# A change to a kernel

A Trainium2 kernel in raw Bass. Each change is traced through the code before it is run; then its result is given, and at the end why.

## The inputs

From the reference program:

~~~python
kernel_name = 'mk_adj_resnorm_d2_adj_r2_2b12ed'
_drawn_inputs = setup_inputs
def setup_inputs(seed: int=0):
    np.random.seed(seed)
    _w = jnp.asarray
    def _rec_inputs():
        import jax
        import jax.numpy as jnp
        _gk = jax.random.key(seed)
        x = -0.000929 + 1 * jax.random.normal(jax.random.fold_in(_gk, 1), (2048, 128), jnp.float32)
        _w = (1.0 + jnp.arange(2048, dtype=jnp.float32)) ** (-0.5)
        _w = _w / _w.mean()
        _pij = jnp.clip(0.000976562 * _w[:, None] * _w[None, :], 0.0, 1.0)
        _a = jax.random.uniform(jax.random.fold_in(_gk, 2), (2048, 2048)) < _pij
        _a = jnp.logical_or(_a, jnp.eye(2048, dtype=bool))
        _af = _a.astype(jnp.float32)
        _af = _af * jax.random.uniform(jax.random.fold_in(_gk, 3), (2048, 2048), jnp.float32, 0.05, 1)
        adj = _af
        return (x, adj)
    x, adj = _rec_inputs()
    def _L0_gnn_setup():
        import jax, jax.numpy as jnp
        import numpy as np
        N = 4096
        D = 128
        key = jax.random.key(seed)
        kx, ka, kw1, kw2 = jax.random.split(key, 4)
        x = jax.random.normal(kx, (N, D), dtype=jnp.float32)
        A = jax.random.uniform(ka, (N, N), dtype=jnp.float32)
        s = 0.05
        W1 = jax.random.normal(kw1, (D, D), dtype=jnp.float32) * s
        b1 = jnp.zeros((D,), dtype=jnp.float32)
        W2 = jax.random.normal(kw2, (D, D), dtype=jnp.float32) * s
        b2 = jnp.zeros((D,), dtype=jnp.float32)
        return {'x': x, 'A': A, 'W1': W1, 'b1': b1, 'W2': W2, 'b2': b2}
    _L0_gnn_all = _L0_gnn_setup()
    _L0_gnn_in = {k: v for k, v in _L0_gnn_all.items() if k in ('W1', 'b1', 'W2', 'b2')}
    del _L0_gnn_all
    def _L1_gnn_setup():
        import jax, jax.numpy as jnp
        import numpy as np
        N = 4096
        F_IN = 128
        FILTERS = 128
        EDGE_PROB = 0.004
        key = jax.random.key(seed)
        k_x, k_a, k_w1, k_w2, k_w3 = jax.random.split(key, 5)
        x = jax.random.normal(k_x, (N, F_IN), dtype=jnp.float32)
        A = (jax.random.uniform(k_a, (N, N)) < EDGE_PROB).astype(jnp.float32)
        scale = 1.0 / np.sqrt(F_IN)
        W1 = jax.random.normal(k_w1, (F_IN, FILTERS), dtype=jnp.float32) * scale
        W2 = jax.random.normal(k_w2, (F_IN, FILTERS), dtype=jnp.float32) * scale
        W3 = jax.random.normal(k_w3, (F_IN, FILTERS), dtype=jnp.float32) * scale
        return {'x': x, 'A': A, 'W1': W1, 'W2': W2, 'W3': W3}
    _L1_gnn_all = _L1_gnn_setup()
    _L1_gnn_in = {k: v for k, v in _L1_gnn_all.items() if k in ('W1', 'W2', 'W3')}
    del _L1_gnn_all
    return {'x': x, 'adj': adj, 'L0_gnn_W1': _L0_gnn_in['W1'], 'L0_gnn_b1': _L0_gnn_in['b1'], 'L0_gnn_W2': _L0_gnn_in['W2'], 'L0_gnn_b2': _L0_gnn_in['b2'], 'L1_gnn_W1': _L1_gnn_in['W1'], 'L1_gnn_W2': _L1_gnn_in['W2'], 'L1_gnn_W3': _L1_gnn_in['W3']}
def setup_inputs(seed=0):
    import zlib
    import numpy as np
    out = dict(_drawn_inputs(seed))
    spreads = {'L0_gnn_b1': (0.0, 0.1), 'L0_gnn_b2': (0.0, 0.1)}
    factors = {}
    for name, (base, spread) in spreads.items():
        noise = np.random.default_rng([zlib.crc32(name.encode()), seed]).standard_normal(out[name].shape)
        drawn = base * np.exp(spread * noise) if base else spread * noise
        out[name] = jnp.asarray(drawn.astype(out[name].dtype))
    for name, factor in factors.items():
        out[name] = (out[name] * factor).astype(out[name].dtype)
    return out
~~~

## The kernel

This version passes the check below.

~~~python
from contextlib import ExitStack
import concourse.bass as bass
from concourse import mybir
P = 128
N = 2048
D = 128
TILES = N // P
CHUNK = 512
CHUNKS = N // CHUNK
TPC = CHUNK // P
GROUPS = 4
STREAMED = TILES // GROUPS - 1
BLOCKS = GROUPS * STREAMED
RING = 4
HOPS = 5
NORMED = (1, 4)
WEIGHTED = (0, 2, 3, 4)
TURNED = (1, 2, 3)
POST_AT = 2
ACT_STEPS = {
    0: {2: ["evacuate"], 6: ["operand"]},
    1: {4: ["evacuate"], 10: ["operand"]},
    2: {4: ["evacuate"], 6: ["operand"]},
    3: {4: ["evacuate"], 6: ["operand"]},
    4: {4: ["evacuate"]},
}
DVE_STEPS = {
    0: {6: ["operand"]},
    1: {6: ["residual", "stats", "moments"], 8: ["apply"], 10: ["operand"]},
    2: {6: ["operand"], 7: ["products"]},
    3: {6: ["operand"], 7: ["products"]},
    4: {6: ["products"], 7: ["stats"], 8: ["moments"], 9: ["apply"]},
}
NORM_STEPS = 4
EPS = 1e-5
assert BLOCKS % RING == 0 and TPC == GROUPS == CHUNKS
F32 = mybir.dt.float32
F32R = mybir.dt.float32r
ALU = mybir.AluOpType
ACT = mybir.ActivationFunctionType
W1, W2, V1, V2, V3, B1, B2 = 0, D, 2 * D, 3 * D, 4 * D, 5 * D, 5 * D + 1
PARAMS = 5 * D + 2
def graph_layers(nc: bass.Bass, a_t, x_t, x_rows, params, out_rows):
    with ExitStack() as ctx:
        def sb(name, shape, dt=F32):
            return ctx.enter_context(nc.sbuf_tensor(name, shape, dt))
        def psum(name, shape, dt=F32):
            return ctx.enter_context(nc.psum_tensor(name, shape, dt))
        def sem(name):
            return ctx.enter_context(nc.semaphore(name))
        adj = sb("adj", [P, CHUNKS, BLOCKS, CHUNK])
        resident_high = sb("resident_high", [P, CHUNKS, GROUPS, CHUNK], F32R)
        resident_low = sb("resident_low", [P, CHUNKS, GROUPS, CHUNK], F32R)
        ring_high = sb("ring_high", [P, RING, CHUNK], F32R)
        ring_low = sb("ring_low", [P, RING, CHUNK], F32R)
        operand_high = sb("operand_high", [P, 2, TILES, D], F32R)
        operand_low = sb("operand_low", [P, 2, TILES, D], F32R)
        nodes = sb("nodes", [P, TILES, D])
        par = sb("par", [P, PARAMS])
        ident = sb("ident", [P, P])
        chunk_t = sb("chunk_t", [P, CHUNK])
        stats = sb("stats", [P, TPC, 6])
        moments = sb("moments", [P, TPC, 2])
        variance = sb("variance", [P, TPC])
        exponent = sb("exponent", [P, TPC])
        rstd = sb("rstd", [P, TPC])
        xt = nodes[:].rearrange("p t d -> p (t d)")
        staged = nodes[:].rearrange("p (j t) d -> p j (t d)", j=GROUPS)
        sums = psum("sums", [P, CHUNKS, CHUNK])
        turned = psum("turned", [P, TPC, D])
        weighted = psum("weighted", [P, TPC, D])
        first_banks = [sums[:, 1, :], sums[:, 2, :], sums[:, 3, :], turned[:].rearrange("p t d -> p (t d)")]
        adj_in = [sem(f"adj_in{n}") for n in range(BLOCKS)]
        staged_in = [sem(f"staged_in{j}") for j in range(GROUPS)]
        x_t_in = [sem(f"x_t_in{g}") for g in range(CHUNKS)]
        weights_in = sem("weights_in")
        x_in = sem("x_in")
        params_in = sem("params_in")
        ident_zero = sem("ident_zero")
        ident_ready = sem("ident_ready")
        high_ready = sem("high_ready")
        low_ready = sem("low_ready")
        block_used = sem("block_used")
        resident_high_ready = sem("resident_high_ready")
        resident_low_ready = sem("resident_low_ready")
        first_multiplied = sem("first_multiplied")
        chunk_summed = sem("chunk_summed")
        chunk_evacuated = sem("chunk_evacuated")
        post_multiplied = sem("post_multiplied")
        operand_high_ready = sem("operand_high_ready")
        taken_over = sem("taken_over")
        residual_added = sem("residual_added")
        norm_step = sem("norm_step")
        exponent_ready = sem("exponent_ready")
        rstd_ready = sem("rstd_ready")
        out_stored = sem("out_stored")
        block = ctx.enter_context(nc.Block())
        @block.sync
        def _(sp):
            def load_streamed(c, n):
                k = n // STREAMED * (STREAMED + 1) + n % STREAMED
                sp.dma_start(adj[:, c, n, :], a_t[c, :, k, :]).then_inc(adj_in[n], 16)
            def load_staged(c, j):
                sp.dma_start(staged[:, j, :], a_t[c, :, j * (STREAMED + 1) + STREAMED, :]).then_inc(staged_in[j], 16)
            sp.dma_start(par[:, W1:W1 + D], params[:, W1:W1 + D]).then_inc(weights_in, 16)
            for g in range(CHUNKS):
                part = slice(g * CHUNK, (g + 1) * CHUNK)
                sp.dma_start(xt[:, part], x_t[:, part]).then_inc(x_t_in[g], 16)
            for n in range(BLOCKS):
                load_streamed(0, n)
                if n % STREAMED == STREAMED - 1:
                    sp.wait_ge(first_multiplied, n // STREAMED + 1)
                    load_staged(0, n // STREAMED)
            sp.dma_start(par[:, W2:], params[:, W2:]).then_inc(params_in, 16)
            for c in range(1, CHUNKS):
                for n in range(BLOCKS):
                    sp.wait_ge(adj_in[n], 16 * c)
                    load_streamed(c, n)
                    if n % STREAMED == STREAMED - 1:
                        sp.wait_ge(resident_low_ready, (c - 1) * GROUPS + n // STREAMED + 1)
                        load_staged(c, n // STREAMED)
            sp.wait_ge(resident_low_ready, CHUNKS * GROUPS)
            sp.dma_start(nodes[:], x_rows).then_inc(x_in, 16)
            for c in range(CHUNKS):
                sp.wait_ge(norm_step, (CHUNKS + c + 1) * NORM_STEPS)
                sp.dma_start(out_rows[:, c * TPC:(c + 1) * TPC, :],
                             nodes[:, c * TPC:(c + 1) * TPC, :]).then_inc(out_stored, 16)
            sp.wait_ge(out_stored, 16 * CHUNKS)
        @block.gpsimd
        def _(pool):
            nc.gpsimd.memset(ident[:], 0.0).then_inc(ident_zero, 1)
            pool.wait_ge(ident_zero, 1)
            nc.gpsimd.affine_select(out=ident[:], in_=ident[:], compare_op=ALU.not_equal, fill=1.0, base=0,
                                    pattern=[[-1, P]], channel_multiplier=1).then_inc(ident_ready, 1)
            nc.gpsimd.memset(exponent[:], -0.5).then_inc(exponent_ready, 1)
            pool.wait_ge(exponent_ready, 1)
            with pool.Fori(0, len(NORMED) * CHUNKS) as n:
                pool.wait_ge(norm_step, n * NORM_STEPS + 3)
                nc.gpsimd.tensor_tensor(rstd[:], variance[:], exponent[:], ALU.pow).then_inc(rstd_ready, 1)
        @block.tensor
        def _(pe):
            def post(hop, c):
                g = hop * CHUNKS + c
                pe.wait_ge(chunk_evacuated, g + 1)
                pe.wait_ge(taken_over, CHUNKS + g)
                for t in range(TPC):
                    tile = chunk_t[:, t * P:(t + 1) * P]
                    if hop in TURNED:
                        last = nc.tensor.transpose(turned[:, t, :], tile, ident[:])
                    if hop in WEIGHTED:
                        w = {0: W2, 2: V1, 3: V2, 4: V3}[hop]
                        last = nc.tensor.matmul(weighted[:, t, :], tile, par[:, w:w + D], start=True, stop=True)
                last.then_inc(post_multiplied, 1)
            def first_product(g):
                pe.wait_ge(x_t_in[g], 16)
                for t in range(TPC):
                    k = g * TPC + t
                    last = nc.tensor.matmul(first_banks[g][:, t * D:(t + 1) * D], xt[:, k * P:(k + 1) * P],
                                            par[:, W1:W1 + D], start=True, stop=True)
                last.then_inc(first_multiplied, 1)
            def chunk(hop, c, before):
                g = hop * CHUNKS + c
                for k in range(TILES):
                    j, i = k // (STREAMED + 1), k % (STREAMED + 1)
                    if isinstance(c, int) and i == 0:
                        pe.wait_ge(taken_over, hop * CHUNKS + j + 1)
                    if k == POST_AT and before:
                        post(*before)
                    y_high, y_low = operand_high[:, hop % 2, k, :], operand_low[:, hop % 2, k, :]
                    out = sums[:, c, :]
                    if i < STREAMED:
                        n = j * STREAMED + i
                        a_high, a_low = ring_high[:, n % RING, :], ring_low[:, n % RING, :]
                        pe.wait_ge(high_ready, g * BLOCKS + n + 1)
                    else:
                        a_high, a_low = resident_high[:, c, j, :], resident_low[:, c, j, :]
                        if hop == 0:
                            pe.wait_ge(resident_high_ready, c * GROUPS + j + 1)
                    nc.tensor.matmul(out, y_high, a_high, start=(k == 0), stop=False)
                    nc.tensor.matmul(out, y_low, a_high, start=False, stop=False)
                    if i < STREAMED:
                        pe.wait_ge(low_ready, g * BLOCKS + n + 1)
                    elif hop == 0:
                        pe.wait_ge(resident_low_ready, c * GROUPS + j + 1)
                    last = nc.tensor.matmul(out, y_high, a_low, start=False, stop=(k == TILES - 1))
                    if i < STREAMED:
                        last.then_inc(block_used, 1)
                last.then_inc(chunk_summed, 1)
            pe.wait_ge(weights_in, 16)
            for g in range(CHUNKS):
                first_product(g)
            pe.wait_ge(ident_ready, 1)
            for hop in range(HOPS):
                chunk(hop, 0, (hop - 1, CHUNKS - 1) if hop else None)
                with pe.Fori(1, CHUNKS) as c:
                    chunk(hop, c, (hop, c - 1))
            post(HOPS - 1, CHUNKS - 1)
        @block.scalar
        def _(act):
            def evacuate(hop, c):
                if hop == 0:
                    act.wait_ge(params_in, 16)
                act.wait_ge(chunk_summed, hop * CHUNKS + c + 1)
                if hop <= 1:
                    b = (B1, B2)[hop]
                    nc.scalar.activation(chunk_t[:], sums[:, c, :], ACT.Relu, bias=par[:, b:b + 1]
                                         ).then_inc(chunk_evacuated, 1)
                else:
                    nc.scalar.activation(chunk_t[:], sums[:, c, :], ACT.Copy).then_inc(chunk_evacuated, 1)
            def post_step(n, hop, c):
                for step in ACT_STEPS[hop].get(n, ()):
                    if step == "evacuate":
                        evacuate(hop, c)
                    else:
                        operand_tiles(hop, c)
            def operand_tiles(hop, c):
                if hop == 1:
                    act.wait_ge(norm_step, (c + 1) * NORM_STEPS)
                    source = nodes[:, bass.ts(c, TPC), :]
                else:
                    act.wait_ge(post_multiplied, hop * CHUNKS + c + 1)
                    source = weighted[:] if hop == 0 else turned[:]
                nc.scalar.activation(operand_high[:, (hop + 1) % 2, bass.ts(c, TPC), :], source, ACT.Copy
                                     ).then_inc(operand_high_ready, 1)
            def first_tiles(g):
                act.wait_ge(first_multiplied, g + 1)
                nc.scalar.activation(operand_high[:, 0, g * TPC:(g + 1) * TPC, :], first_banks[g], ACT.Copy
                                     ).then_inc(operand_high_ready, 1)
            def chunk(hop, c, before):
                g = hop * CHUNKS + c
                for n in range(BLOCKS):
                    if before:
                        post_step(n, *before)
                    j, i = n // STREAMED, n % STREAMED
                    if hop == 0:
                        if i == 0 and not before:
                            first_tiles(j)
                        act.wait_ge(adj_in[n], 16 * c + 16)
                    if before or n >= RING:
                        act.wait_ge(block_used, g * BLOCKS + n - RING + 1)
                    nc.scalar.activation(ring_high[:, n % RING, :], adj[:, c, n, :], ACT.Copy).then_inc(high_ready, 1)
                    if hop == 0 and i == STREAMED - 1:
                        act.wait_ge(staged_in[j], 16 * c + 16)
                        nc.scalar.activation(resident_high[:, c, j, :], staged[:, j, :], ACT.Copy
                                             ).then_inc(resident_high_ready, 1)
            for hop in range(HOPS):
                chunk(hop, 0, (hop - 1, CHUNKS - 1) if hop else None)
                with act.Fori(1, CHUNKS) as c:
                    chunk(hop, c, (hop, c - 1))
            evacuate(HOPS - 1, CHUNKS - 1)
        @block.vector
        def _(dve):
            def residual(c):
                group = nodes[:, c * TPC:(c + 1) * TPC, :]
                dve.wait_ge(x_in, 16)
                dve.wait_ge(post_multiplied, CHUNKS + c + 1)
                nc.vector.tensor_tensor(group, turned[:], group, ALU.add).then_inc(residual_added, 1)
            def add_products(hop, c):
                group = nodes[:, bass.ts(c, TPC), :]
                dve.wait_ge(post_multiplied, hop * CHUNKS + c + 1)
                nc.vector.scalar_tensor_tensor(group, weighted[:], 1.0 / 3.0, group, ALU.mult, ALU.add
                                               ).then_inc(taken_over, 1)
            def norm_stats(hop, c):
                n = c if hop == 1 else c + CHUNKS
                if hop == 1:
                    dve.wait_ge(residual_added, c + 1)
                else:
                    dve.wait_ge(taken_over, (hop + 1) * CHUNKS + c + 1)
                for t in range(TPC):
                    last = nc.vector.bn_stats(stats[:, t, :], nodes[:, c * TPC + t, :])
                last.then_inc(norm_step, 1)
            def norm_moments(hop, c):
                n = c if hop == 1 else c + CHUNKS
                dve.wait_ge(norm_step, n * NORM_STEPS + 1)
                for t in range(TPC):
                    last = nc.vector.bn_aggr(moments[:, t, :], stats[:, t, :])
                last.then_inc(norm_step, 1)
                dve.wait_ge(norm_step, n * NORM_STEPS + 2)
                nc.vector.tensor_scalar(variance[:], moments[:, :, 1], EPS, None, ALU.add).then_inc(norm_step, 1)
            def norm_apply(hop, c):
                n = c if hop == 1 else c + CHUNKS
                dve.wait_ge(rstd_ready, n + 1)
                for t in range(TPC):
                    tile = nodes[:, c * TPC + t, :]
                    last = nc.vector.tensor_scalar(tile, tile, moments[:, t, 0:1], rstd[:, t:t + 1],
                                                   ALU.subtract, ALU.mult)
                last.then_inc(norm_step, 1)
            def operand_tiles(hop, c):
                dve.wait_ge(operand_high_ready, (hop + 1) * CHUNKS + c + 1)
                high, low = (o[:, (hop + 1) % 2, bass.ts(c, TPC), :] for o in (operand_high, operand_low))
                source = {0: weighted[:], 1: nodes[:, bass.ts(c, TPC), :]}.get(hop, turned[:])
                split = nc.vector.tensor_tensor(low, source, high.bitcast(F32), ALU.subtract)
                if hop < 2:
                    split.then_inc(taken_over, 1)
            def post_step(n, hop, c):
                for step in DVE_STEPS[hop].get(n, ()):
                    if step == "residual":
                        residual(c)
                    elif step == "operand":
                        operand_tiles(hop, c)
                    elif step == "products":
                        add_products(hop, c)
                    elif step == "stats":
                        norm_stats(hop, c)
                    elif step == "moments":
                        norm_moments(hop, c)
                    elif step == "apply":
                        norm_apply(hop, c)
            def first_tiles(g):
                dve.wait_ge(operand_high_ready, g + 1)
                high, low = (o[:, 0, g * TPC:(g + 1) * TPC, :] for o in (operand_high, operand_low))
                nc.vector.tensor_tensor(low, first_banks[g], high.bitcast(F32), ALU.subtract).then_inc(taken_over, 1)
            def chunk(hop, c, before):
                g = hop * CHUNKS + c
                for n in range(BLOCKS):
                    if before:
                        post_step(n, *before)
                    j, i = n // STREAMED, n % STREAMED
                    if hop == 0 and i == 0 and not before:
                        first_tiles(j)
                    dve.wait_ge(high_ready, g * BLOCKS + n + 1)
                    nc.vector.tensor_tensor(ring_low[:, n % RING, :], adj[:, c, n, :],
                                            ring_high[:, n % RING, :].bitcast(F32), ALU.subtract).then_inc(low_ready, 1)
                    if hop == 0 and i == STREAMED - 1:
                        dve.wait_ge(resident_high_ready, c * GROUPS + j + 1)
                        nc.vector.tensor_tensor(resident_low[:, c, j, :], staged[:, j, :],
                                                resident_high[:, c, j, :].bitcast(F32), ALU.subtract
                                                ).then_inc(resident_low_ready, 1)
            for hop in range(HOPS):
                chunk(hop, 0, (hop - 1, CHUNKS - 1) if hop else None)
                if hop in NORMED:
                    for c in range(1, CHUNKS):
                        chunk(hop, c, (hop, c - 1))
                else:
                    with dve.Fori(1, CHUNKS) as c:
                        chunk(hop, c, (hop, c - 1))
            for n in range(BLOCKS):
                post_step(n, HOPS - 1, CHUNKS - 1)
def kernel(x, adj, L0_gnn_W1, L0_gnn_b1, L0_gnn_W2, L0_gnn_b2, L1_gnn_W1, L1_gnn_W2, L1_gnn_W3):
    import numpy as np
    import concourse.bacc as bacc
    from concourse.bass_utils import run_bass_kernel_spmd
    x, adj = np.asarray(x), np.asarray(adj)
    arrays = {
        "a_t": adj.reshape(CHUNKS, CHUNK, TILES, P).transpose(0, 3, 2, 1),
        "x_t": x.T,
        "x_rows": x.reshape(TILES, P, D).transpose(1, 0, 2),
        "params": np.concatenate([np.asarray(L0_gnn_W1), np.asarray(L0_gnn_W2), np.asarray(L1_gnn_W1),
                                  np.asarray(L1_gnn_W2), np.asarray(L1_gnn_W3),
                                  np.asarray(L0_gnn_b1)[:, None], np.asarray(L0_gnn_b2)[:, None]], axis=1),
    }
    arrays = {name: np.ascontiguousarray(a) for name, a in arrays.items()}
    nc = bacc.Bacc("TRN2", target_bir_lowering=False, num_devices=1, dynamic_dma_scratch_size=1024)
    ins = [nc.dram_tensor(name, a.shape, F32, kind="ExternalInput").ap() for name, a in arrays.items()]
    out_rows = nc.dram_tensor("out_rows", (P, TILES, D), F32, kind="ExternalOutput").ap()
    graph_layers(nc, *ins, out_rows)
    r = run_bass_kernel_spmd(nc, [arrays], core_ids=[0])
    return np.asarray(r.results[0]["out_rows"]).transpose(1, 0, 2).reshape(N, D)
~~~

## The check

Each version is built for the chip and then run in the instruction-level simulator with its race detector on. The run must end, and the outputs must be finite and agree with the reference within bounds. A version can fail by a data race, a semaphore race, a deadlock, NaN or inf, wrong values, a read of memory that it has not written, or a refusal by the build. The simulator fills memory that was never written with NaN and refuses most reads of bytes that still belong to an earlier tile.

## Change 1, to the kernel above

~~~diff
--- before.py
+++ after.py
@@ -26,12 +26,13 @@
 }
 DVE_STEPS = {
     0: {6: ["operand"]},
-    1: {6: ["residual", "stats", "moments"], 8: ["apply"], 10: ["operand"]},
+    1: {5: ["residual"], 6: ["stats", "moments"], 8: ["apply"], 10: ["operand"]},
     2: {6: ["operand"], 7: ["products"]},
     3: {6: ["operand"], 7: ["products"]},
-    4: {6: ["products"], 7: ["stats"], 8: ["moments"], 9: ["apply"]},
+    4: {6: ["products", "stats"], 7: ["moments"], 9: ["apply"]},
 }
 NORM_STEPS = 4
+HALVES = 2
 EPS = 1e-5
 assert BLOCKS % RING == 0 and TPC == GROUPS == CHUNKS
 F32 = mybir.dt.float32
@@ -95,6 +96,17 @@
         rstd_ready = sem("rstd_ready")
         out_stored = sem("out_stored")
         block = ctx.enter_context(nc.Block())
+        half_tiles = TPC // HALVES
+        last_hop_groups = [slice(c * TPC, (c + 1) * TPC) for c in range(CHUNKS - 1)]
+        last_hop_groups += [slice(t, t + half_tiles) for t in range(TILES - TPC, TILES, half_tiles)]
+        last_banks = [weighted, turned]
+        whole_groups = len(NORMED) * CHUNKS - 1
+        def measured(n):
+            if isinstance(n, int) and n > whole_groups:
+                return measured(n - 1) + NORM_STEPS - 1
+            return n * NORM_STEPS + 3
+        def applied(n):
+            return n * NORM_STEPS + NORM_STEPS if n < whole_groups else measured(whole_groups + HALVES - 1) + n - whole_groups + 1
         @block.sync
         def _(sp):
             def load_streamed(c, n):
@@ -121,11 +133,10 @@
                         load_staged(c, n // STREAMED)
             sp.wait_ge(resident_low_ready, CHUNKS * GROUPS)
             sp.dma_start(nodes[:], x_rows).then_inc(x_in, 16)
-            for c in range(CHUNKS):
-                sp.wait_ge(norm_step, (CHUNKS + c + 1) * NORM_STEPS)
-                sp.dma_start(out_rows[:, c * TPC:(c + 1) * TPC, :],
-                             nodes[:, c * TPC:(c + 1) * TPC, :]).then_inc(out_stored, 16)
-            sp.wait_ge(out_stored, 16 * CHUNKS)
+            for n, tiles in enumerate(last_hop_groups):
+                sp.wait_ge(norm_step, applied(CHUNKS + n))
+                sp.dma_start(out_rows[:, tiles, :], nodes[:, tiles, :]).then_inc(out_stored, 16)
+            sp.wait_ge(out_stored, 16 * len(last_hop_groups))
         @block.gpsimd
         def _(pool):
             nc.gpsimd.memset(ident[:], 0.0).then_inc(ident_zero, 1)
@@ -134,9 +145,14 @@
                                     pattern=[[-1, P]], channel_multiplier=1).then_inc(ident_ready, 1)
             nc.gpsimd.memset(exponent[:], -0.5).then_inc(exponent_ready, 1)
             pool.wait_ge(exponent_ready, 1)
-            with pool.Fori(0, len(NORMED) * CHUNKS) as n:
-                pool.wait_ge(norm_step, n * NORM_STEPS + 3)
+            with pool.Fori(0, whole_groups) as n:
+                pool.wait_ge(norm_step, measured(n))
                 nc.gpsimd.tensor_tensor(rstd[:], variance[:], exponent[:], ALU.pow).then_inc(rstd_ready, 1)
+            for half in range(HALVES):
+                part = slice(half * half_tiles, (half + 1) * half_tiles)
+                pool.wait_ge(norm_step, measured(whole_groups + half))
+                nc.gpsimd.tensor_tensor(rstd[:, part], variance[:, part], exponent[:, part], ALU.pow
+                                        ).then_inc(rstd_ready, 1)
         @block.tensor
         def _(pe):
             def post(hop, c):
@@ -194,7 +210,14 @@
                 chunk(hop, 0, (hop - 1, CHUNKS - 1) if hop else None)
                 with pe.Fori(1, CHUNKS) as c:
                     chunk(hop, c, (hop, c - 1))
-            post(HOPS - 1, CHUNKS - 1)
+            pe.wait_ge(taken_over, HOPS * CHUNKS + CHUNKS - 1)
+            for half in range(HALVES):
+                pe.wait_ge(chunk_evacuated, HOPS * CHUNKS + half)
+                for t in range(half_tiles):
+                    k = half * half_tiles + t
+                    last = nc.tensor.matmul(last_banks[half][:, t, :], chunk_t[:, k * P:(k + 1) * P],
+                                            par[:, V3:V3 + D], start=True, stop=True)
+                last.then_inc(post_multiplied, 1)
         @block.scalar
         def _(act):
             def evacuate(hop, c):
@@ -247,7 +270,10 @@
                 chunk(hop, 0, (hop - 1, CHUNKS - 1) if hop else None)
                 with act.Fori(1, CHUNKS) as c:
                     chunk(hop, c, (hop, c - 1))
-            evacuate(HOPS - 1, CHUNKS - 1)
+            act.wait_ge(chunk_summed, HOPS * CHUNKS)
+            for half in range(HALVES):
+                part = slice(half * half_tiles * P, (half + 1) * half_tiles * P)
+                nc.scalar.activation(chunk_t[:, part], sums[:, CHUNKS - 1, part], ACT.Copy).then_inc(chunk_evacuated, 1)
         @block.vector
         def _(dve):
             def residual(c):
@@ -260,30 +286,24 @@
                 dve.wait_ge(post_multiplied, hop * CHUNKS + c + 1)
                 nc.vector.scalar_tensor_tensor(group, weighted[:], 1.0 / 3.0, group, ALU.mult, ALU.add
                                                ).then_inc(taken_over, 1)
-            def norm_stats(hop, c):
-                n = c if hop == 1 else c + CHUNKS
-                if hop == 1:
-                    dve.wait_ge(residual_added, c + 1)
-                else:
-                    dve.wait_ge(taken_over, (hop + 1) * CHUNKS + c + 1)
-                for t in range(TPC):
-                    last = nc.vector.bn_stats(stats[:, t, :], nodes[:, c * TPC + t, :])
+            def norm_stats(tiles):
+                for t, tile in enumerate(tiles):
+                    last = nc.vector.bn_stats(stats[:, t, :], nodes[:, tile, :])
                 last.then_inc(norm_step, 1)
-            def norm_moments(hop, c):
-                n = c if hop == 1 else c + CHUNKS
-                dve.wait_ge(norm_step, n * NORM_STEPS + 1)
-                for t in range(TPC):
-                    last = nc.vector.bn_aggr(moments[:, t, :], stats[:, t, :])
+            def norm_moments(n, tiles, at=0):
+                dve.wait_ge(norm_step, measured(n) - 2)
+                for t in range(len(tiles)):
+                    last = nc.vector.bn_aggr(moments[:, at + t, :], stats[:, t, :])
                 last.then_inc(norm_step, 1)
-                dve.wait_ge(norm_step, n * NORM_STEPS + 2)
-                nc.vector.tensor_scalar(variance[:], moments[:, :, 1], EPS, None, ALU.add).then_inc(norm_step, 1)
-            def norm_apply(hop, c):
-                n = c if hop == 1 else c + CHUNKS
+                dve.wait_ge(norm_step, measured(n) - 1)
+                nc.vector.tensor_scalar(variance[:, at:at + len(tiles)], moments[:, at:at + len(tiles), 1], EPS, None,
+                                        ALU.add).then_inc(norm_step, 1)
+            def norm_apply(n, tiles, at=0):
                 dve.wait_ge(rstd_ready, n + 1)
-                for t in range(TPC):
-                    tile = nodes[:, c * TPC + t, :]
-                    last = nc.vector.tensor_scalar(tile, tile, moments[:, t, 0:1], rstd[:, t:t + 1],
-                                                   ALU.subtract, ALU.mult)
+                for t, tile in enumerate(tiles):
+                    t += at
+                    last = nc.vector.tensor_scalar(nodes[:, tile, :], nodes[:, tile, :], moments[:, t, 0:1],
+                                                   rstd[:, t:t + 1], ALU.subtract, ALU.mult)
                 last.then_inc(norm_step, 1)
             def operand_tiles(hop, c):
                 dve.wait_ge(operand_high_ready, (hop + 1) * CHUNKS + c + 1)
@@ -301,11 +321,14 @@
                     elif step == "products":
                         add_products(hop, c)
                     elif step == "stats":
-                        norm_stats(hop, c)
-                    elif step == "moments":
-                        norm_moments(hop, c)
-                    elif step == "apply":
-                        norm_apply(hop, c)
+                        if hop == 1:
+                            dve.wait_ge(residual_added, c + 1)
+                        else:
+                            dve.wait_ge(taken_over, (hop + 1) * CHUNKS + c + 1)
+                        norm_stats(range(c * TPC, (c + 1) * TPC))
+                    else:
+                        n = c if hop == 1 else CHUNKS + c
+                        {"moments": norm_moments, "apply": norm_apply}[step](n, range(c * TPC, (c + 1) * TPC))
             def first_tiles(g):
                 dve.wait_ge(operand_high_ready, g + 1)
                 high, low = (o[:, 0, g * TPC:(g + 1) * TPC, :] for o in (operand_high, operand_low))
@@ -334,8 +357,17 @@
                 else:
                     with dve.Fori(1, CHUNKS) as c:
                         chunk(hop, c, (hop, c - 1))
-            for n in range(BLOCKS):
-                post_step(n, HOPS - 1, CHUNKS - 1)
+            groups = [range(t.start, t.stop) for t in last_hop_groups[-HALVES:]]
+            for half, tiles in enumerate(groups):
+                added = nodes[:, tiles.start:tiles.stop, :]
+                dve.wait_ge(post_multiplied, HOPS * CHUNKS + half)
+                nc.vector.scalar_tensor_tensor(added, last_banks[half][:, 0:half_tiles, :], 1.0 / 3.0, added,
+                                               ALU.mult, ALU.add).then_inc(taken_over, 1)
+                dve.wait_ge(taken_over, (HOPS + 1) * CHUNKS + half)
+                norm_stats(tiles)
+                norm_moments(whole_groups + half, tiles, half * half_tiles)
+            for half, tiles in enumerate(groups):
+                norm_apply(whole_groups + half, tiles, half * half_tiles)
 def kernel(x, adj, L0_gnn_W1, L0_gnn_b1, L0_gnn_W2, L0_gnn_b2, L1_gnn_W1, L1_gnn_W2, L1_gnn_W3):
     import numpy as np
     import concourse.bacc as bacc
~~~

### Trace

1. The diff, hunk by hunk.
- `DVE_STEPS`: hop 1 `residual` moves from step 6 to 5; hop 4 `stats` moves from 7 to 6 and `moments` from 8 to 7. `HALVES = 2`.
- Helpers: `half_tiles` = 2, `last_hop_groups`, `last_banks`, `whole_groups` = 7, `measured`, `applied`; numbers on `norm_step`.
- SP: five output stores instead of four; `norm_step`, `out_stored`.
- Pool: loop of 7, then two half-width `pow` calls on `rstd`, `variance`.
- PE: the last `post` becomes two halves, into `weighted` and `turned`.
- ACT: the last `evacuate` becomes two halves of `chunk_t`.
- DVE: the norm functions take tile ranges, the waits for stats move into `post_step`, and a new tail handles the halves.

2. Hop 1 `residual` at step 5. Can it block what it waits for? It needs `post_multiplied` at 4+c+1. PE posts at `k == POST_AT` = 2, after blocks 0 and 1, and waits `chunk_evacuated`. ACT evacuates at step 4, before writing ring block 4; blocks 0 to 3 need only earlier `block_used` counts. DVE has issued ring_low 0 to 4 by step 5, and PE needs only lows 0 and 1 before the post. ACT's block 4, which DVE needs first, waits for one used block of the new chunk, and PE uses block 0 before its post. The post also waits `taken_over` at 4+g, met by the previous chunk's operand at step 10. `x_in` depends on hop 0 residents only, all finished in hop 0. No cycle forms.

3. Hop 4 steps. `products` at 6 raises `taken_over`: 4 first tiles, 4 each for hops 0 to 3 make 20, then 21+c. The moved wait `(hop + 1) * CHUNKS + c + 1` is 21 for c=0 and 23 for c=2. The wait stands before `norm_stats`, so the in-place add is complete before `bn_stats` reads. For hop 1, `residual_added` at c+1 is kept likewise. Moments at 7 wait `measured(n) - 2`: n=4 gives 17, which is 16 from hop 1 plus one stats increment. Apply at 9 waits `rstd_ready` 5 for n=4. These agree. Slices with `c` are formed from plain integers because hops 1 and 4 are unrolled, and chunk (2,0) receives (1,3).

4. `norm_step` at the tail. Groups 0 to 6 leave 7*4 = 28. Half 0: stats 29, aggregation 30, variance 31. Half 1: 32, 33, 34. Apply: 35, 36. `measured(7)` = 31; `measured(8)` = 31+3 = 34. The moments waits are 29 and 30, then 32 and 33. `applied(7)` = 34+0+1 = 35, `applied(8)` = 36. `applied(4)` to `applied(6)` give 20, 24, 28. In the Pool loop `n` is not an int, so `measured(n)` falls through to n*4+3: 3 first, 15 at n=3, 27 at n=6. Every increment is DVE's, on a queue the Trainium skill's PSUM page calls strict FIFO, so no other increment can meet a wait.

5. Does Pool overlap DVE harmfully? After 31, Pool reads `variance[:, 0:2]` and writes `rstd[:, 0:2]` while DVE works on half 1, writing `variance[:, 2:4]` and `moments[:, 2:4, :]`. The columns are disjoint. The earlier reader of `rstd`, the apply of group 6, raised 28 before 31. DVE's first overwrite of `variance` follows its own wait for `rstd_ready` 7. `rstd_ready` then goes 8, 9, and `norm_apply(7)` and `norm_apply(8)` wait 8 and 9.

6. `stats[:, 0:2, :]` is reused by both halves without an offset. Could half 1's `bn_stats` overwrite what half 0's `bn_aggr` still reads? The variance instruction of half 0 is preceded by `dve.wait_ge(norm_step, measured(n) - 1)` = 30, raised by the last `bn_aggr`, and half 1 begins after it. `moments` half 0 overwrites group 6's scalars only past the wait for 29, which stands behind that group's apply at 28. Closed by those waits.

7. The ACT halves. `evacuate` for hop 4 had one wait, `chunk_summed` at 20, and `act.wait_ge(chunk_summed, HOPS * CHUNKS)` keeps it. The former reader of `chunk_t`, post (4,2), is issued at k=2 of chunk (4,3), before its last matmul; PE matmuls complete in program order, so 20 covers it. Half 0 writes columns 0:256, half 1 writes 256:512. `chunk_evacuated` stands at 19 beforehand and becomes 20, 21; PE waits `HOPS * CHUNKS + half` = 20, 21. PE reading tiles 0 and 1 while ACT writes tiles 2 and 3 touches different columns.

8. The PE halves. `taken_over` before the tail is 4+19 = 23, equal to `HOPS * CHUNKS + CHUNKS - 1`. That is raised by products (4,2), the last reader of `weighted`. Is `turned` free? Its last readers are hop 3's operand copies of chunk 3: ACT's high copy, signalled by `operand_high_ready`, then DVE's low subtraction, which raises nothing itself. DVE's later products instruction of (3,3) does raise `taken_over`, to 20, and DVE is in order, so 23 covers both readers. Hop 4 is outside `TURNED`, so nothing writes it since.

9. Could the second half collide with DVE's read? `weighted` and `turned` are each [128, 4, 128] fp32, 2 KiB per partition, a bank apiece. DVE reads `weighted` while PE writes `turned`; ACT then reads a `sums` bank. The Trainium skill says `PSUM_COLLISION` is by bank and quadrant, so these are apart. PE never returns to `weighted`. Each matmul uses `start=True, stop=True`, so clearing bits on the neighbouring tile loses no sum. Half 1 takes k=2,3 of `chunk_t` into slots 0,1 of `turned`, and DVE reads `last_banks[half][:, 0:half_tiles, :]`: the same slots.

10. DVE tail counts and tiles. `post_multiplied` is 19 before, then 20, 21; DVE waits `HOPS * CHUNKS + half`. `taken_over` becomes 24, 25; DVE waits 24 and 25. `last_hop_groups[-2:]` are slices 12:14 and 14:16, the tiles of chunk 3. The add has one PSUM tensor input, which the skill's limit for VectorE permits. The apply uses `t += at` for `moments` and `rstd`, matching where they were written. All values are those of the unhalved arithmetic.

11. Stores. SP waits 20, 24, 28, 35, 36; the fourth store reads tiles 12:14 while DVE may still write 14:16, disjoint. The final count is 16*5 = 80, the number of stores times 16, and only this sum is waited on. No buffer is added, and Pool's new operands are SBUF slices.

12. Weighing. No wait is out of reach and no overlap is left open. The riskiest new access is PE's write into `turned`, closed by `pe.wait_ge(taken_over, HOPS * CHUNKS + CHUNKS - 1)`; next is the reuse of `stats`, closed by the wait for 30. The version should pass.

Verdict before the run: it passes the check (chance of passing: 93 in 100).

### Result

The version passed the check.

## Why change 1 passed

A near version deadlocked:

~~~text
DeadlockException: Deadlock detected!
simulate(): machine quiescent with 13 timeline(s) still parked — deadlock:
  Core 0: DVE waits for an instruction of its own.
  The program has branches, so an instruction said to be still to come may never run.
  Core 0: DVE is stuck at I-3365 (BNStatsAggregate, kernel.py:290): norm_step (Sem137) is 32 and must be >= 33. DVE I-3366 (BNStatsAggregate, kernel.py:290) would add 1, but comes 1 instruction after this wait, on the same engine; 3 more instructions would add to it.
  Core 0: SP is stuck at I-185 (DMACopy, kernel.py:131): norm_step (Sem137) is 32 and must be >= 36. DVE I-3366 (BNStatsAggregate, kernel.py:290) would add
~~~

From that version to this one (the hunks that bear on the fault; 2 others are left out):

~~~diff
--- before.py
+++ after.py
@@ -101,4 +101,11 @@
         last_hop_groups += [slice(t, t + half_tiles) for t in range(TILES - TPC, TILES, half_tiles)]
         last_banks = [weighted, turned]
+        whole_groups = len(NORMED) * CHUNKS - 1
+        def measured(n):
+            if isinstance(n, int) and n > whole_groups:
+                return measured(n - 1) + NORM_STEPS - 1
+            return n * NORM_STEPS + 3
+        def applied(n):
+            return n * NORM_STEPS + NORM_STEPS if n < whole_groups else measured(whole_groups + HALVES - 1) + n - whole_groups + 1
         @block.sync
         def _(sp):
@@ -128,5 +135,5 @@
             sp.dma_start(nodes[:], x_rows).then_inc(x_in, 16)
             for n, tiles in enumerate(last_hop_groups):
-                sp.wait_ge(norm_step, (CHUNKS + n + 1) * NORM_STEPS)
+                sp.wait_ge(norm_step, applied(CHUNKS + n))
                 sp.dma_start(out_rows[:, tiles, :], nodes[:, tiles, :]).then_inc(out_stored, 16)
             sp.wait_ge(out_stored, 16 * len(last_hop_groups))
@@ -139,11 +146,10 @@
             nc.gpsimd.memset(exponent[:], -0.5).then_inc(exponent_ready, 1)
             pool.wait_ge(exponent_ready, 1)
-            whole_groups = len(NORMED) * CHUNKS - 1
             with pool.Fori(0, whole_groups) as n:
-                pool.wait_ge(norm_step, n * NORM_STEPS + 3)
+                pool.wait_ge(norm_step, measured(n))
                 nc.gpsimd.tensor_tensor(rstd[:], variance[:], exponent[:], ALU.pow).then_inc(rstd_ready, 1)
             for half in range(HALVES):
                 part = slice(half * half_tiles, (half + 1) * half_tiles)
-                pool.wait_ge(norm_step, (whole_groups + half) * NORM_STEPS + 3)
+                pool.wait_ge(norm_step, measured(whole_groups + half))
                 nc.gpsimd.tensor_tensor(rstd[:, part], variance[:, part], exponent[:, part], ALU.pow
                                         ).then_inc(rstd_ready, 1)
@@ -286,9 +292,9 @@
                 last.then_inc(norm_step, 1)
             def norm_moments(n, tiles, at=0):
-                dve.wait_ge(norm_step, n * NORM_STEPS + 1)
+                dve.wait_ge(norm_step, measured(n) - 2)
                 for t in range(len(tiles)):
                     last = nc.vector.bn_aggr(moments[:, at + t, :], stats[:, t, :])
                 last.then_inc(norm_step, 1)
-                dve.wait_ge(norm_step, n * NORM_STEPS + 2)
+                dve.wait_ge(norm_step, measured(n) - 1)
                 nc.vector.tensor_scalar(variance[:, at:at + len(tiles)], moments[:, at:at + len(tiles), 1], EPS, None,
                                         ALU.add).then_inc(norm_step, 1)
~~~

The easiest place to break was the `norm_step` count at the tail. The code increments it four times per whole group, but the tail runs both halves through stats, aggregation and variance before either `norm_apply`. Seven whole groups leave 28; half 0 raises 29, 30, 31, and half 1's stats raise 32, not 33.

The line that keeps this right is `return measured(n - 1) + NORM_STEPS - 1`: `measured(8)` is 34, so `dve.wait_ge(norm_step, measured(n) - 2)` asks for 32.

The near version asked for `n * NORM_STEPS + 1`, which is 33 for n = 8. The message shows exactly that: `norm_step` is 32 and must be >= 33, and the increment that would help is the aggregation behind the wait on the same engine. A wait that only a later instruction of its own in-order queue can satisfy never ends; the code and the message give that rule.

The message also shows SP already waiting for 36. Its old wait of 32 for tiles 12:14 had therefore been met before any tail `norm_apply`. The wait `applied(CHUNKS + n)` now asks for 35, after that half's apply. What the early store would have delivered was not run to the end.

On a chip. No chip run of this version is shown, and a pass in the simulator leaves that open.

The trace in hindsight. The forecast was right. Step 4 decided it: 28, then 29 to 34, then 35 and 36, against moments waits of 29, 30, 32, 33 and store waits of 35, 36, all as recounted.

Step 2 has one false detail: the post's `taken_over` wait is "met by the previous chunk's operand at step 10". For c = 0 the wait is for 8, raised by the hop 0 operand of chunk 3, which `DVE_STEPS` places at step 6. The closing of that suspicion stands.

The simulator pass settles for the checker the doubts about `stats` reuse (step 6) and `turned` (step 8). No step rested on left-out lines.

To carry over. When a tail splits one group into halves and moves a counted step (here the apply) after both, recount the semaphore increment by increment and compare every wait on it, on the incrementing engine, the other engines and the stores.
